# A change to a kernel

A Trainium2 kernel in raw Bass. Each change is traced through the code before it is run; then its result is given, and at the end why.

## The inputs

From the reference program:

~~~python
kernel_name = 'mk_gnn_ffn_d1_gnn_r32_de2da1'
~~~

The reference program's inputs, by name, type and shape:

~~~text
x: float32 [3125, 256]
src: int32 [53125]
dst: int32 [53125]
L0_gnn_W_proj1: float32 [256, 256]
L0_gnn_b_proj1: float32 [256]
L0_gnn_W_l1: float32 [256, 256]
L0_gnn_b_l1: float32 [256]
L0_gnn_W_r1: float32 [256, 256]
L0_gnn_W_proj2: float32 [256, 256]
L0_gnn_b_proj2: float32 [256]
L0_gnn_W_l2: float32 [256, 256]
L0_gnn_b_l2: float32 [256]
L0_gnn_W_r2: float32 [256, 256]
L0_ffn_W_fx: float32 [256, 512]
L0_ffn_b_fx: float32 [512]
L0_ffn_W_x: float32 [256, 512]
L0_ffn_b_x: float32 [512]
L0_ffn_W_slice: float32 [64, 64]
L0_ffn_b_slice: float32 [64]
L0_ffn_W_q: float32 [64, 64]
L0_ffn_W_k: float32 [64, 64]
L0_ffn_W_v: float32 [64, 64]
L0_ffn_W_out: float32 [512, 256]
L0_ffn_b_out: float32 [256]
L0_ffn_temperature: float32 [1, 8, 1, 1]
~~~

## The kernel

This version passes the check below. Parts that the changes do not touch are left out, as marked.

~~~python
from contextlib import ExitStack
import concourse.bass as bass
from concourse import mybir
ALU = mybir.AluOpType
ACT = mybir.ActivationFunctionType
AX_X = mybir.AxisListType.X
F32 = mybir.dt.float32
F16 = mybir.dt.float16
I32 = mybir.dt.int32
U32 = mybir.dt.uint32
P = 128
C = 256
KC = C // P
class Chain:
# ... lines 15 to 20 left out
    def loop(self, passes, per):
        self.done = passes * per
        self.start, self.per = self.n, per
    def end(self, passes):
        assert self.n == self.start + self.per, (self.n - self.start, self.per)
        self.n, self.done = self.start + passes * self.per, 0
def kernel_body(nc, x, src, dst, Wp1, bp1, Wl1, bl1, Wr1, Wp2, bp2, Wl2, bl2, Wr2,
                        W_fx, b_fx, W_xT, b_xT, W_slice, b_slice, W_q, W_k, W_v, W_out, b_out,
                        temperature, out):
    N = x.shape[0]
    E = src.shape[0]
    TN = 125
    T = N // TN
    D5 = 5
    Q = N // D5
# ... lines 36 to 38 left out
    KEYS = T * D5
    CT = 4
    CN = CT * TN
    CH = T // CT
    H, G = temperature.shape[1], W_slice.shape[1]
    D = W_slice.shape[0]
# ... lines 45 to 47 left out
    assert T * TN == N and Q * D5 == N and ROW * TN == E and CH * CT + 1 == T and TN == 5 * T
    assert C == 2 * P and H * G == 4 * P and D == 64 and G == 64
    SUB = 4
    GC = CN // D5 // SUB
    GROUPS = CH * GC + TN // D5 // SUB + 1
    assert GC * SUB * D5 == CN and (GROUPS - 1) * SUB + 1 == Q and GC == T
    OH_SLOT = [q % 3 for q in range(GC - 1)] + [1]
    OH_AGE = [4, 2, 4] + [3] * (GC - 4) + [2]
# ... lines 56 to 63 stand in the diff
    RG = 5
    ROUNDS = ROW // RG
    GT = 5
    assert ROUNDS * RG == ROW and E % N == 0 and T % GT == 0
    g_sum_dram = nc.dram_tensor("g_sum_scratch", (T, TN, 2 * C), F32, kind="Internal").ap()
    g_y_dram = nc.dram_tensor("g_y_scratch", (N, 2 * C), F16, kind="Internal").ap()
# ... lines 70 to 73 left out
    xp_dram = nc.dram_tensor("xp_scratch", (N, 2 * C), F16, kind="Internal").ap()
    x1_dram = nc.dram_tensor("x1_scratch", (T, TN, C), F32, kind="Internal").ap()
    cnt_dram = nc.dram_tensor("cnt_scratch", (N,), F32, kind="Internal").ap()
# ... lines 77 to 79 left out
    with ExitStack() as ctx:
        def sb(name, shape, dt=F32):
            return ctx.enter_context(nc.sbuf_tensor(name, shape, dt))
        def sem(name):
            return ctx.enter_context(nc.semaphore(name))
        adj = sb("adj", [P, T, N + 1], F16)
        adj_words = T * (N + 1) // 2
        y = sb("y", [P, T, 2 * C], F16)
        ps = ctx.enter_context(nc.psum_tensor("ps", [P, 8, 512], F32))
# ... lines 89 to 97 left out
        key_t = sb("key_t", [P, Q + 3], F16)
        low_t = sb("low_t", [P, Q + 3], F16)
# ... lines 100 to 156 left out
        cnt = r.take([TN, T])
# ... lines 158 to 175 left out
        y_half = r.take([TN, 2, 2 * C], F16)
# ... lines 177 to 185 left out
        iota_low = r.take([P, P, 2], F16)
        iota_key = r.take([P, KEYS, 2], F16)
        oh_low = r.take([P, 3 * SUB // 2, P, 2], F16)
        oh_key = r.take([P, 3 * SUB // 2, KEYS, 2], F16)
# ... lines 190 to 210 left out
        f_ones_row = r.take([1, TN])
# ... lines 212 to 231 left out
        wo = r.take([D, H, C])
        bo = r.take([1, C])
# ... lines 234 to 248 left out
        osT = r.take([D, HG])
        t_sb = r.take([P, PAIRS, C])
        w_st = r.take([P, 2, PAIRS, TN])
# ... lines 252 to 254 left out
        consts, dve_consts = sem("consts"), sem("dve_consts")
# ... lines 256 to 259 left out
        keys_ready, turned, tables_ready = sem("keys_ready"), sem("turned"), sem("tables_ready")
        rt_row, rt_done, rt_ready, fold_done, fold_ready, fold_stored = (sem(n) for n in (
            "rt_row", "rt_done", "rt_ready", "fold_done", "fold_ready", "fold_stored"))
        cnt_out, cnt_in, rcnt_ready = sem("cnt_out"), sem("cnt_in"), sem("rcnt_ready")
        cnt_rows_ready, total_done, covered_ready = sem("cnt_rows_ready"), sem("total_done"), sem("covered_ready")
# ... lines 265 to 270 left out
        oh_ready, built, stored = sem("oh_ready"), sem("built"), sem("adj_stored")
# ... lines 272 to 296 left out
        w_st_ready, out_done, out_ready = sem("w_st_ready"), sem("out_done"), sem("out_ready")
# ... lines 298 to 300 left out
        def _(sp):
            def load_x(t, par):
                sp.dma_start(x_in[:, par, :], x_t[bass.ds(t, 1)].rearrange("a p c -> p (a c)")).then_inc(x_loaded[par], 16)
            def store_xr(n, par):
                sp.wait_ge(xr_ready[0], n + 1)
                sp.dma_start(xr_dram[bass.ds(n, 1)].rearrange("a p c -> p (a c)"), xr_o[:, par, :]).then_inc(xr_stored[0][par], 16)
            def load_layer(Wp, Wr, Wl, bp, bl, done):
# ... lines 308 to 310 left out
                sp.dma_start(bias_l[:, :], bl.rearrange("(a c) -> a c", a=1).to_broadcast([P, C])).then_inc(done, 16)
# ... lines 312 to 327 left out
            def load_and_store(i, par):
                t, m = 2 * i + 6 - par, 2 * i + 2 - par
                sp.wait_ge(xn_ready, 2 * i + 5 - par)
                load_x(t, par)
                store_xr(m, par)
            with sp.Fori(0, 2) as i:
                load_and_store(i, 1)
                load_and_store(i, 0)
            sp.wait_ge(fold_ready, 2)
            sp.dma_start(wxs_dram, wxs_o).then_inc(fold_stored, 16)
            sp.dma_start(bxs_dram, bxs_o.rearrange("a h g -> a (h g)")).then_inc(fold_stored, 16)
            with sp.Fori(2, (T - 5) // 2) as i:
                load_and_store(i, 1)
                load_and_store(i, 0)
            for m in range(T - 4, T):
                store_xr(m, m % 2)
            sp.wait_ge(cnt_rows_ready, 1)
            sp.dma_start(cnt_dram.rearrange("(p c) -> p c", c=T), cnt).then_inc(cnt_out, 16)
            sp.wait_ge(cnt_out, 16)
            sp.dma_start(rcnt[0:TN, :], cnt_dram.rearrange("(t p) -> p t", p=TN), allow_slow_non_contiguous=True).then_inc(cnt_in, 16)
            def load_xr(k, n, j, first, chunk=0):
                if not first:
                    if k == 0:
                        sp.wait_ge(x_turned[1], n - CT + 1)
                    else:
                        sp.wait_ge(x1_stored[j], 16 * chunk)
                sp.dma_start(o_t[:, j, :], (xr_dram, xr2_dram)[k][bass.ds(n, 1)].rearrange("a p c -> p (a c)")).then_inc(xr_loaded[k][j], 16)
# ... lines 355 to 365 left out
            with sp.Fori(1, CH) as ch:
# ... lines 367 to 375 left out
            def load_res(n, j, first):
                if not first:
                    sp.wait_ge(x1_ready, n - CT + 1)
                sp.dma_start(x_res[:, j, :], x_t[bass.ds(n, 1)].rearrange("a p c -> p (a c)")).then_inc(res_loaded[j], 16)
# ... lines 380 to 394 left out
            sp.wait_ge(fold_stored, 32)
            sp.dma_start(wxs, wxs_dram).then_inc(slice_w_in, 16)
            sp.dma_start(bxs, bxs_dram).then_inc(slice_w_in, 16)
            def load_f(t, j, first):
                if not first:
                    sp.wait_ge(f_xn_ready, t - R + 1)
                sp.dma_start(f_in[:, j, :], x1_dram[bass.ds(t, 1)].rearrange("a p c -> p (a c)")).then_inc(f_loaded[j], 16)
# ... lines 402 to 408 left out
            sp.dma_start(wo, W_out.rearrange("(h d) c -> d h c", d=D)).then_inc(mid_w_in, 16)
            sp.dma_start(bo, b_out.rearrange("(a c) -> a c", a=1)).then_inc(mid_w_in, 16)
# ... lines 411 to 415 left out
            def load_out(t, par, first):
                if not first:
                    sp.wait_ge(out_ready, t - 1)
                sp.dma_start(y_in[:, par, :], x1_dram[bass.ds(t, 1)].rearrange("a p c -> p (a c)")).then_inc(out_in[par], 16)
# ... lines 420 to 426 left out
        def _(pool):
# ... lines 428 to 430 left out
            pool.iota(thr, [[T, TN]], base=0, channel_multiplier=0, **small).then_inc(consts, 1)
            pool.iota(base5, [[D5, 5]], base=0, channel_multiplier=T, **small)
            pool.iota(own, [[1, T]], base=0, channel_multiplier=T, **small).then_inc(consts, 1)
            pool.affine_select(out=ident[:, :], in_=ones, compare_op=ALU.is_equal, fill=0.0, base=0,
                               pattern=[[-1, P]], channel_multiplier=1).then_inc(consts, 1)
            pool.iota(iota_low, [[1, P], [0, 2]], base=0, channel_multiplier=0, **small)
            pool.iota(iota_key, [[1, KEYS], [0, 2]], base=1, channel_multiplier=0, **small)
            pool.memset(key_t[:, Q:Q + 3], 0.0)
            pool.memset(eps, EPS_LN)
            pool.memset(low_t[:, Q:Q + 3], 0.0).then_inc(consts, 1)
            pool.wait_ge(r0_ready, 1)
            pool.indirect_dma_start(picked, None, dst.rearrange("(p k) -> p k", k=ROW),
                                    bass.IndirectOffsetOnAxis(ap=r0_i.bitcast(U32), axis=0)).then_inc(row_in, 16)
            dst_1, src_1 = dst.rearrange("(e a) -> e a", a=1), src.rearrange("(e a) -> e a", a=1)
            pool.wait_ge(start_ready, 1)
            pool.indirect_dma_start(coarse, None, dst_1,
                                    bass.IndirectOffsetOnAxis(ap=start_i.bitcast(U32), axis=0)).then_inc(coarse_in, 16)
            pool.wait_ge(fine_ready, 1)
            for i in range(5):
                at = bass.IndirectOffsetOnAxis(ap=start5_i[:, i, 0:1].bitcast(U32), axis=0)
# ... lines 451 to 459 left out
            pool.wait_ge(covered_ready, 1)
            is_covered = pool.value_load(covered[0:1, 0:1], min_val=0, max_val=1)
            with pool.If(is_covered == 1):
# ... lines 463 to 468 stand in the diff
                general_tables(0)
                pool.dma_start(g_y_dram.rearrange("(t p) c -> p t c", p=TN), y[0:TN, :, :]).then_inc(g_y_out, 16)
                pool.iota(g_node, [[TN, T]], base=0, channel_multiplier=1, **small).then_inc(g_node_ready, 1)
                pieces = dst.rearrange("(s n) -> s n", n=N)
                pool.dma_start(g_all_i, pieces[0:1].to_broadcast([TN, N])).then_inc(g_all_in, 16)
                with pool.Fori(1, E // N) as s_:
                    pool.wait_ge(g_all_used, s_)
                    pool.dma_start(g_all_i, pieces[bass.ds(s_, 1)].to_broadcast([TN, N])).then_inc(g_all_in, 16)
                pool.wait_ge(g_y_out, 16)
            pool.nop()
            def general_gathers(k):
                table = g_y_dram if k == 0 else xp_dram
                def sweep(s_):
                    chunk = (T // GT) * k + s_
                    def group(i, slot):
                        u = ROW * chunk + RG * i + slot
                        pool.wait_ge(g_free, u + 2)
                        pool.wait_ge(g_idx_ready, u + 2 * k + 2)
                        pool.tensor_copy(g_idx[:, (slot + 1) % RG, 0:1], g_src[:, bass.ds(RG * i + slot + 1, 1)]
                                         ).then_inc(g_idx_ready, 1)
                        pool.indirect_dma_start(g_rows[:, slot, :], None, table,
                                                bass.IndirectOffsetOnAxis(ap=g_idx[:, slot, 0:1].bitcast(U32), axis=0)
                                                ).then_inc(g_in[slot], 16)
                    with pool.Fori(0, ROUNDS) as i:
                        for slot in range(RG):
                            group(i, slot)
                    pool.wait_ge(g_sum_ready, chunk + 1)
                    pool.dma_start(g_sum_dram[bass.ds(GT * s_, GT)].rearrange("t p c -> p t c"), g_sum).then_inc(g_sum_out, 16)
                with pool.If(is_covered == 1):
                    pool.nop()
                with pool.Else():
                    if k:
                        pool.wait_ge(stored, GROUPS)
# ... lines 502 to 518 left out
            def store_2(n, par, half=True):
                pool.wait_ge(lo_ready[1], n + 1)
                pool.dma_start(xp_t[bass.ds(n, 1)].rearrange("a p c -> p (a c)"),
                               y_half[:, par, :] if half else y[0:TN, LAST, :]).then_inc(y_half_stored[par], 16)
                pool.wait_ge(xr_ready[1], n + 1)
                pool.dma_start(xr2_dram[bass.ds(n, 1)].rearrange("a p c -> p (a c)"), xr_o[:, par, :]).then_inc(xr_stored[1][par], 16)
# ... lines 525 to 536 left out
            def store_x1(n, j):
                pool.wait_ge(stats2_ready, n + 1)
                pool.dma_start(x1_dram[bass.ds(n, 1)].rearrange("a p c -> p (a c)"), o_t[:, j, :]).then_inc(x1_stored[j], 16)
# ... lines 540 to 554 left out
            def quotient(t, j, first):
# ... lines 556 to 558 left out
                pool.tensor_tensor(f_w[:, j, :].rearrange("p (h g) -> p h g", h=H), f_e[:, j, :].rearrange("p (h g) -> p h g", h=H),
                                   f_rs[:, j, :].unsqueeze(2).to_broadcast([TN, H, G]), ALU.mult).then_inc(fw_ready, 1)
# ... lines 561 to 566 left out
            def store_out(t, par):
                pool.wait_ge(out_ready, t + 1)
                pool.dma_start(out_t[bass.ds(t, 1)].rearrange("a p c -> p (a c)"), y_o[:, par, :]).then_inc(out_stored[par], 16)
# ... lines 570 to 576 left out
        def _(pe):
# ... lines 578 to 584 left out
            def project(k, n, par):
                pe.wait_ge(hT_ready[k], n + 1)
                if not isinstance(n, int) or n >= 1:
# ... lines 588 to 593 left out
                if not isinstance(n, int) or n >= 1:
# ... lines 595 to 598 left out
            def times_wl(k, n, par):
                pe.wait_ge(xpT_ready[k], n + 1)
                if not isinstance(n, int) or n >= 1:
# ... lines 602 to 605 left out
            def front(n, par):
                if not isinstance(n, int) or n < T:
                    turn(0, n, xn[:, par, :])
                if not isinstance(n, int) or n >= 2:
# ... lines 610 to 615 stand in the diff
            front(0, 0)
            pe.wait_ge(weights_in, 16 * 5)
            for n in range(1, 5):
                front(n, n % 2)
            pe.wait_ge(fold_in, 16 * 5)
            for kc in range(KC):
                for h in range(H):
                    last = pe.matmul(ps[:, kc, h * G:(h + 1) * G], wxT[:, h, kc * P:(kc + 1) * P], wsl, start=True, stop=True)
            for h in range(H):
                last = pe.matmul(ps[0:1, 2, h * G:(h + 1) * G], bxT[:, h:h + 1], wsl, start=True, stop=True)
# ... lines 626 to 629 left out
            for n in range(5, 8):
                front(n, n % 2)
            pe.wait_ge(fold_ready, 2)
            for i in range(5):
                pe.wait_ge(keys_ready, i + 1)
                if i >= 3:
                    pe.wait_ge(tables_ready, 2 * (i - 2))
# ... lines 637 to 665 stand in the diff
                    pe.wait_ge(sq_done[k], n - 1)
                if k == 0 and not general:
                    pe.wait_ge(stored, GC * ch + -(-T * (j + 1) // SUB) if not isinstance(n, int) or n < LAST else GROUPS)
                if general:
                    pe.wait_ge(g_sum_in[j], 16 * (ch + 1 + k * (CH + (j == 0))))
                    pe.matmul(ps[0:TN, j % 2, :], ident[0:TN, 0:TN], g_ring[0:TN, j, :], start=True, stop=True).then_inc(agg_done[k], 1)
                for t in range(T):
                    if not general:
                        if k == 1 and isinstance(n, int) and n == 0:
# ... lines 675 to 677 left out
                                pe.wait_ge(y_in2[t // 8], 16)
                        last = pe.matmul(ps[0:TN, j % 2, :], adj[0:TN, t, bass.ds(TN * n, TN)], y[0:TN, t, :],
                                         start=(t == 0), stop=(t == LAST))
                        if t == LAST:
# ... lines 682 to 689 stand in the diff
                            s = T * j + t
                            if s % SUB == 0 and s // SUB < groups:
                                count(GC * ch + LEAD + s // SUB, LEAD + s // SUB)
                            if nexts and t == TURN_AT:
                                turn(1, CT * (ch - 1) + j, o_t[:, j, :])
                            if nexts and t == PROJECT_AT:
                                project(1, CT * (ch - 1) + j, j % 2)
                            if nexts and t == WL_AT:
                                times_wl(1, CT * (ch - 1) + j, j % 2)
                        sum_tile(0, ch, j, general, steps)
                chunk(0, GC, False)
                pe.wait_ge(w2_in, 16 * 5)
                chunk(1, GC, True)
                with pe.Fori(2, CH - 1) as ch:
                    chunk(ch, GC, True)
                chunk(CH - 1, GROUPS - GC * (CH - 1) - LEAD, True)
# ... lines 706 to 730 left out
            def general_sweeps(k):
                def sweep(s_):
                    chunk = (T // GT) * k + s_
                    def group(i, slot, first=False, final=False):
                        pe.wait_ge(g_in[slot], 16 * (ROUNDS * chunk + i + 1))
                        pe.wait_ge(g_oh_ready, ROW * chunk + RG * i + slot + 1)
# ... lines 737 to 776 left out
            def logits(t, j):
# ... lines 778 to 780 left out
                to = ps[0:TN, 4 if j % 2 == 0 else 7, :]
                for kc in range(KC):
                    pe.matmul(to, f_xT[:, j, kc, :], wxs[:, kc, :], start=(kc == 0), stop=False)
                pe.matmul(to, f_ones_row, bxs, start=False, stop=True).then_inc(lg_done, 1)
# ... lines 785 to 832 left out
            for h in range(H):
                hs = slice(h * G, (h + 1) * G)
                last = pe.matmul(ps[0:G, 6, h * D:(h + 1) * D], tokT[:, hs], wv, start=True, stop=True)
# ... lines 836 to 838 left out
            for h in range(H):
                hs = slice(h * G, (h + 1) * G)
                last = pe.matmul(ps[0:G, 7, hs], qT[:, hs], kT[:, hs], start=True, stop=True)
            last.then_inc(mid_pe, 1)
            pe.wait_ge(mid_dve, 6)
            for h in range(H):
                last = pe.transpose(ps[0:G, 4, h * G:(h + 1) * G], a_w[:, h, :], ident[0:G, 0:G])
# ... lines 846 to 848 left out
            for h in range(H):
                last = pe.matmul(ps[0:D, 5, h * G:(h + 1) * G], v_sb[:, h * D:(h + 1) * D], aT[:, h * G:(h + 1) * G],
                                 start=True, stop=True)
            last.then_inc(mid_pe, 1)
            pe.wait_ge(mid_dve, 8)
# ... lines 854 to 860 stand in the diff
                if not first:
# ... lines 862 to 869 stand in the diff
            outputs(2, 0, False)
            with pe.Fori(0, (T - 3) // 2) as i:
                outputs(2 * i + 3, 1, False)
                outputs(2 * i + 4, 0, False)
        @block.scalar
        def _(act):
# ... lines 876 to 878 left out
            def turned_x(k, n, par):
                act.wait_ge(x_turned[k], n + 1)
                if not isinstance(n, int) or n >= 2:
                    act.wait_ge(xr_done[k], n - 1)
                act.activation(hT[:, par].rearrange("p k n -> p (k n)"), ps[:, 4, 0:KC * TN], ACT.Copy).then_inc(hT_ready[k], 1)
            def projected(k, n, par):
                act.wait_ge(xpT_done[k], n + 1)
                if not isinstance(n, int) or n >= 2:
# ... lines 887 to 890 left out
            def high(k, n, to):
                act.wait_ge(y_done[k], n + 1)
                act.activation(to, ps[0:TN, 6, 0:C], ACT.Copy).then_inc(hi_ready[k], 1)
            def table(i, at, to):
                act.wait_ge(turned, i + 1)
                act.activation(to[:, 0:Q].rearrange("e (p i) -> e i p", i=5)[:, i, :], ps[:, i % 3, at:at + TN],
                               ACT.Copy).then_inc(tables_ready, 1)
            def front(n, par):
                if not isinstance(n, int) or n < T:
                    turned_x(0, n, par)
                if not isinstance(n, int) or n >= 2:
                    high(0, n - 2, y[0:TN, bass.ds(n - 2, 1), 0:C].rearrange("p a c -> p (a c)"))
                if not isinstance(n, int) or n + 2 < T:
# ... lines 904 to 909 stand in the diff
            std_of(1, 1)
            for n in range(8):
                front(n, n % 2)
            for i in range(5):
# ... lines 914 to 933 stand in the diff
            def norms(k, ch, tiles):
                act.wait_ge(sq_done[k], CT * ch + tiles)
                act.activation(nrm[:, 0:tiles], ss[:, 0:tiles], ACT.Sqrt).then_inc(nrm_ready[k], 1)
            def half_high(n, par, stores):
# ... lines 938 to 958 stand in the diff
                            turned_x(1, CT * (ch - 1) + j, j % 2)
                        if nexts and t == PROJECT_AT:
                            projected(1, CT * (ch - 1) + j, j % 2)
                        if nexts and t == WL_AT:
                            half_high(CT * (ch - 1) + j, j % 2, 2 * (ch - 1) + j // 2)
            chunk(0, GC, False)
            act.wait_ge(xr_done[0], T)
            act.wait_ge(w2_in, 16 * 5)
            chunk(1, GC, True)
            with act.Fori(2, CH - 1) as ch:
                chunk(ch, GC, True)
            chunk(CH - 1, GROUPS - GC * (CH - 1) - LEAD, True)
# ... lines 971 to 1003 left out
            def f_turned(t, j):
# ... lines 1005 to 1007 left out
                act.activation(f_xT[:, j].rearrange("p k n -> p (k n)"), ps[:, 5, 0:KC * TN], ACT.Copy).then_inc(f_xT_ready, 1)
# ... lines 1009 to 1011 left out
            def w_turned(t):
                act.wait_ge(wT_done, t + 1)
                act.activation(w_tr[:, :, bass.ds(TN * t, TN)], ps[:, 6, 0:PAIRS * TN].rearrange("p (k n) -> p k n", k=PAIRS),
                               ACT.Copy).then_inc(wT_ready, 1)
# ... lines 1016 to 1032 left out
            act.activation(sT[:, 0, :], ps[:, 4, :], ACT.Copy).then_inc(mid_act, 1)
            act.wait_ge(mid_pe, 3)
            act.activation(qT, ps[0:D, 4, :], ACT.Copy).then_inc(mid_act, 1)
            act.wait_ge(mid_pe, 5)
            act.activation(v_sb, ps[0:G, 6, :], ACT.Copy).then_inc(mid_act, 1)
# ... lines 1038 to 1040 left out
        def _(dve):
            c = Chain(dve, dve_steps)
            def later(n, m):
                return not isinstance(n, int) or n >= m
# ... lines 1045 to 1053 left out
            def norm_x(n, par):
                dve.wait_ge(std_ready, n + 1)
                if later(n, 1):
                    dve.wait_ge(xn_ready, n)
                c.link(dve.reciprocal(rstd, std[:, par:par + 1]))
                if later(n, 2):
                    dve.wait_ge(x_turned[0], n - 1)
                dve.tensor_scalar(xn[:, par, :], x_in[:, par, :], mv[:, par, 0:1], rstd, ALU.subtract, ALU.mult).then_inc(xn_ready, 1)
            def low(k, n, half):
                dve.wait_ge(hi_ready[k], n + 1)
                dve.tensor_tensor(half[:, C:2 * C], ps[0:TN, 6, 0:C], half[:, 0:C], ALU.subtract).then_inc(lo_ready[k], 1)
            def add_bias(k, n, par, stores):
                dve.wait_ge(xr_done[k], n + 1)
                if later(n, 2):
                    dve.wait_ge(xr_stored[k][par], 16 * stores)
                dve.tensor_tensor(xr_o[:, par, :], ps[0:TN, 7, 0:C], bias_l[0:TN, :], ALU.add).then_inc(xr_ready[k], 1)
            def front(n, par, loads):
                if not isinstance(n, int) or n + 1 < T:
                    norm_x(n + 1, 1 - par)
                if not isinstance(n, int) or n + 2 < T:
                    row_stats_x(n + 2, par, loads)
                if later(n, 2):
                    low(0, n - 2, y[0:TN, bass.ds(n - 2, 1), :].rearrange("p a c -> p (a c)"))
                if not isinstance(n, int) or n + 2 < T:
# ... lines 1078 to 1083 stand in the diff
            dve.tensor_scalar(step, thr, rowmax, None, ALU.is_gt).then_inc(step_ready, 1)
            row_stats_x(0, 0, 1)
            row_moments(0, 0)
            dve.wait_ge(r0_done, 1)
# ... lines 1088 to 1093 left out
            front(0, 0, 2)
            front(1, 1, 2)
# ... lines 1096 to 1101 left out
            front(2, 0, 3)
            front(3, 1, 3)
# ... lines 1104 to 1106 left out
            dve.tensor_copy(rtemp_row, rtemp.unsqueeze(2).to_broadcast([1, H, G])).then_inc(rt_row, 1)
# ... lines 1108 to 1114 left out
            front(4, 0, 4)
            front(5, 1, 4)
            dve.wait_ge(fold_done, 1)
            dve.wait_ge(rt_done, 1)
            dve.tensor_copy(rtemp_all, ps[:, 3, :]).then_inc(rt_ready, 1)
            dve.wait_ge(rt_ready, 1)
# ... lines 1121 to 1123 left out
            c.link(dve.tensor_tensor(bxs_t, ps[0:1, 2, :].rearrange("p (h g) -> p h g", h=H),
                                     bsl.unsqueeze(1).to_broadcast([1, H, G]), ALU.add))
            dve.tensor_tensor(bxs_o, bxs_t, rtemp_row, ALU.mult).then_inc(fold_ready, 1)
            front(6, 0, 5)
            for i in range(5):
# ... lines 1129 to 1135 left out
                c.link(dve.scalar_tensor_tensor(out=valid[:, i], in0=dl[:, i], scalar=float(D5), in1=ge0[:, i],
                                                op0=ALU.is_lt, op1=ALU.mult))
                c.link(dve.scalar_tensor_tensor(out=pair_f[:, i], in0=hi_i[:, i], scalar=float(D5), in1=dl[:, i],
                                                op0=ALU.mult, op1=ALU.add))
# ... lines 1140 to 1161 stand in the diff
            dve.wait_ge(rcnt_ready, 1)
            is_covered = dve.value_load(covered[0:1, 0:1], min_val=0, max_val=1)
            def general_one_hots(k):
                def sweep(s_):
                    chunk, rel = (T // GT) * k + s_, (T // GT + 1) * k + s_
                    def group(i, slot):
                        kk = RG * i + slot
                        dve.wait_ge(g_rel_ready, rel + 1)
                        dve.wait_ge(g_free, ROW * chunk + kk + 1)
                        dve.tensor_scalar(g_oh[:, slot, :], g_iota, g_rel[:, bass.ds(kk, 1)], None, ALU.is_equal).then_inc(g_oh_ready, 1)
                    with dve.Fori(0, ROUNDS) as i:
                        for slot in range(RG):
                            group(i, slot)
# ... lines 1175 to 1177 left out
                    if not isinstance(chunk, int) or chunk > 0:
                        dve.wait_ge(g_sum_out, 16 * chunk)
                    dve.tensor_copy(g_sum, ps[0:TN, 0:GT, :]).then_inc(g_sum_ready, 1)
                if k:
                    dve.wait_ge(g_rel_ready, T // GT + 1)
                    dve.wait_ge(stored, GROUPS)
# ... lines 1184 to 1189 left out
                with dve.Fori(1, T // GT) as s_:
# ... lines 1191 to 1193 left out
            with dve.Else():
# ... lines 1195 to 1199 left out
                with dve.Fori(0, E // N) as s_:
                    g.loop(s_, T + 1)
# ... lines 1202 to 1204 left out
                    for t in range(T):
                        g.link(dve.tensor_scalar(g_eq, g_all, g_node[:, t:t + 1], None, ALU.is_equal, ALU.add,
                                                 accum_out=g_part[:, t:t + 1]))
                    g.link(dve.tensor_tensor(g_cnt, g_cnt, g_part, ALU.add))
                g.end(E // N)
                g.link(dve.tensor_scalar(g_cnt, g_cnt, 1.0, None, ALU.max))
                g.link(dve.reciprocal(rcnt[0:TN, :], g_cnt))
# ... lines 1212 to 1228 stand in the diff
                for half in range(KC):
                    last = dve.scalar_tensor_tensor(out=o_t[:, j, :], in0=ps[0:TN, j % 2, half * C:(half + 1) * C],
                                                    scalar=rcnt[0:TN, bass.ds(n, 1)], in1=o_t[:, j, :],
# ... lines 1232 to 1248 left out
                if k == 1:
                    row_stats(ch, tiles - 1)
            def row_stats(ch, j):
# ... lines 1252 to 1277 stand in the diff
            dve.wait_ge(w2_in, 16 * 5)
            chunk(1, GC, True)
            with dve.Fori(2, CH - 1) as ch:
                c.loop(ch - 2, CT + 2)
                chunk(ch, GC, True)
# ... lines 1283 to 1288 stand in the diff
                if 2 <= p:
                    low(1, n - 2, y_half[:, p % 2, :])
                if p <= CT:
                    add_bias(1, n - 1, (p - 1) % 2, (n - 1) // 2)
# ... lines 1293 to 1295 left out
            add_bias(1, LAST, 0, LAST // 2)
            low(1, LAST, y[0:TN, LAST, :])
# ... lines 1298 to 1310 left out
            with dve.Fori(1, CH) as ch:
                c.loop(ch - 1, CT + 2)
                chunk_2(ch)
            c.end(CH - 1)
# ... lines 1315 to 1330 left out
            def normed(t, j, first, loads):
# ... lines 1332 to 1334 left out
                dve.tensor_scalar(f_xn[:, j, 0:C], f_in[:, j, :], mean2[:, bass.ds(t, 1)],
                                  rstd2[:, bass.ds(t, 1)], ALU.subtract, ALU.mult).then_inc(f_xn_ready, 1)
            def softmax(t, j, first):
                bank = ps[0:TN, 4 if j % 2 == 0 else 7, :].rearrange("p (h g) -> p h g", h=H)
# ... lines 1339 to 1343 left out
                dve.tensor_tensor(e, bank, f_mx[:, j, :].unsqueeze(2).to_broadcast([TN, H, G]), ALU.subtract).then_inc(sub_ready, 1)
# ... lines 1345 to 1382 left out
            dve.tensor_tensor(a_e, sc, am.unsqueeze(2).to_broadcast([G, H, G]), ALU.subtract).then_inc(mid_dve, 1)
# ... lines 1384 to 1386 left out
            dve.tensor_tensor(a_w, a_e, a_r.unsqueeze(2).to_broadcast([G, H, G]), ALU.mult).then_inc(mid_dve, 1)
            dve.wait_ge(mid_pe, 7)
            dve.tensor_copy(aT, ps[0:G, 4, :]).then_inc(mid_dve, 1)
            dve.wait_ge(mid_pe, 8)
            dve.tensor_copy(osT, ps[0:D, 5, :]).then_inc(mid_dve, 1)
            dve.wait_ge(mid_pe, 9)
            for b in range(2):
                dve.tensor_copy(t_sb[:, 2 * b:2 * b + 2, :].rearrange("p k c -> p (k c)"), ps[:, 6 + b, :]).then_inc(mid_dve, 1)
            def stage(t, par, first):
                if not first:
                    dve.wait_ge(out_done, t - 1)
                dve.tensor_copy(w_st[:, par], w_tr[:, :, bass.ds(TN * t, TN)]).then_inc(w_st_ready, 1)
            def finish(t, par, stores, loads):
                dve.wait_ge(out_done, t + 1)
# ... lines 1401 to 1441 left out
~~~

## The check

Each version is built for the chip and then run in the instruction-level simulator with its race detector on. The run must end, and the outputs must be finite and agree with the reference within bounds. A version can fail by a data race, a semaphore race, a deadlock, NaN or inf, wrong values, a read of memory that it has not written, or a refusal by the build. The simulator fills memory that was never written with NaN and refuses most reads of bytes that still belong to an earlier tile.

## Change 1, to the kernel above

~~~diff
--- before.py
+++ after.py
@@ -56,8 +56,10 @@
     BANK = [2 + q % 2 for q in range(GC)]
     BANK_AGE = [1, 3] + [2] * (GC - 2)
     LEAD = 10
-    TURN_AT, PROJECT_AT, WL_AT = 8, 14, 20
+    TURN_AT, PROJECT_AT, WL_AT = 14, 18, 23
     LAST_AT = [8, 12, 16, 21]
+    EARLY = T - 6
+    EARLY_GROUPS = {n: [g for g in range(LEAD) if g * (T + 2 - EARLY) // LEAD == n - EARLY] for n in range(EARLY, T + 2)}
     HG = H * G
     PAIRS = HG // P
     R = 4
@@ -463,6 +465,7 @@
                 pool.nop()
             with pool.Else():
                 pool.wait_ge(lo_ready[0], T)
+                pool.wait_ge(stored, LEAD)
                 pool.wait_ge(cnt_out, 16)
                 pool.wait_ge(fold_stored, 32)
                 pool.wait_ge(total_done, 1)
@@ -610,6 +613,16 @@
                     times_wl(0, n - 2, par)
                 if not isinstance(n, int) or 1 <= n <= T:
                     project(0, n - 1, 1 - par)
+            def count(g, q):
+                q %= GC
+                bank, slot = BANK[q], OH_SLOT[q]
+                pe.wait_ge(oh_ready, g + 1)
+                if not isinstance(g, int) or g >= BANK_AGE[q]:
+                    pe.wait_ge(stored, g - BANK_AGE[q] + 1)
+                for a in range(SUB):
+                    last = pe.matmul(ps[:, bank, a * KEYS:(a + 1) * KEYS], oh_low[:, slot * 2 + a // 2, :, a % 2],
+                                     oh_key[:, slot * 2 + a // 2, :, a % 2], start=True, stop=True)
+                last.then_inc(built, 1)
             pe.wait_ge(consts, 3)
             pe.wait_ge(step_ready, 1)
             pe.matmul(ps[0:TN, 3, 0:1], step, ones[0:TN, 0:1], start=True, stop=True).then_inc(r0_done, 1)
@@ -637,29 +650,21 @@
                 pe.transpose(ps[:, i % 3, 0:TN], key_f[:, i, :], ident[0:TN, 0:TN])
                 pe.transpose(ps[:, i % 3, P:P + TN], low_f[:, i, :], ident[0:TN, 0:TN]).then_inc(turned, 1)
                 front(8 + i, i % 2)
-            with pe.Fori(0, (T - 13) // 2) as i:
+            with pe.Fori(0, (EARLY - 13) // 2) as i:
                 front(2 * i + 13, 1)
                 front(2 * i + 14, 0)
-            for n in range(T, T + 2):
-                front(n, n % 2)
             pe.wait_ge(rt_ready, 1)
             pe.wait_ge(cnt_rows_ready, 1)
             pe.matmul(ps[0:1, 3, 0:1], cnt_row, ones[0:TN, 0:1], start=True, stop=True).then_inc(total_done, 1)
             pe.wait_ge(covered_ready, 1)
             pe.wait_ge(tables_ready, 10)
+            for n in range(EARLY, T + 2):
+                front(n, n % 2)
+                for g in EARLY_GROUPS[n]:
+                    count(g, g)
             pe.wait_ge(lo_ready[0], T)
             pe.wait_ge(xr_ready[0], T)
             is_covered = pe.value_load(covered[0:1, 0:1], min_val=0, max_val=1)
-            def count(g, q):
-                q %= GC
-                bank, slot = BANK[q], OH_SLOT[q]
-                pe.wait_ge(oh_ready, g + 1)
-                if not isinstance(g, int) or g >= BANK_AGE[q]:
-                    pe.wait_ge(stored, g - BANK_AGE[q] + 1)
-                for a in range(SUB):
-                    last = pe.matmul(ps[:, bank, a * KEYS:(a + 1) * KEYS], oh_low[:, slot * 2 + a // 2, :, a % 2],
-                                     oh_key[:, slot * 2 + a // 2, :, a % 2], start=True, stop=True)
-                last.then_inc(built, 1)
             def sum_tile(k, ch, j, general, steps):
                 n = CT * ch + j
                 if not isinstance(n, int) or n >= 2:
@@ -682,8 +687,6 @@
                             last.then_inc(agg_done[k], 1)
                     steps(t)
             def layer_1(general):
-                for g in range(LEAD):
-                    count(g, g)
                 def chunk(ch, groups, nexts):
                     for j in range(CT):
                         def steps(t):
@@ -854,7 +857,9 @@
             for h in range(H):
                 k = h // 2
                 to = ps[(h % 2) * G:(h % 2 + 1) * G, 6 + k // 2, (k % 2) * C:(k % 2 + 1) * C]
-                last = pe.matmul(to, osT[:, h * G:(h + 1) * G], wo[:, h, :], start=True, stop=True)
+                last = pe.matmul(to, osT[:, h * G:(h + 1) * G], wo[:, h, :], start=True, stop=h > 0)
+                if h == 0:
+                    pe.matmul(to, f_ones_row[:, 0:G], bo, start=False, stop=True)
             last.then_inc(mid_pe, 1)
             def outputs(t, par, first):
                 pe.wait_ge(w_st_ready, t + 1)
@@ -862,8 +867,8 @@
                     pe.wait_ge(out_ready, t - 1)
                 to = ps[0:TN, par, 0:C]
                 for k in range(PAIRS):
-                    pe.matmul(to, w_st[:, par, k, :], t_sb[:, k, :], start=(k == 0), stop=False)
-                pe.matmul(to, f_ones_row, bo, start=False, stop=True).then_inc(out_done, 1)
+                    last = pe.matmul(to, w_st[:, par, k, :], t_sb[:, k, :], start=(k == 0), stop=(k == PAIRS - 1))
+                last.then_inc(out_done, 1)
             pe.wait_ge(mid_dve, 10)
             outputs(0, 0, True)
             outputs(1, 1, True)
@@ -904,6 +909,15 @@
                     std_of(n + 2, par)
                 if not isinstance(n, int) or 1 <= n <= T:
                     projected(0, n - 1, 1 - par)
+            def store_counts(g, q):
+                act.wait_ge(built, g + 1)
+                if isinstance(g, int) and g == GROUPS - 1:
+                    act.activation(adj[:, :, N - D5:N], ps[:, BANK[q % GC], 0:KEYS].rearrange("p (s d) -> p s d", s=T),
+                                   ACT.Copy).then_inc(stored, 1)
+                    return
+                act.activation(adj[:, :, bass.ds(g * SUB * D5, SUB * D5)].rearrange("p s (q d) -> p q s d", q=SUB),
+                               ps[:, BANK[q % GC], 0:SUB * KEYS].rearrange("p (q s d) -> p q s d", q=SUB, s=T),
+                               ACT.Copy).then_inc(stored, 1)
             act.wait_ge(consts, 4)
             act.wait_ge(weights_in, 16 * 5)
             std_of(0, 0)
@@ -914,20 +928,17 @@
                 table(i, 0, key_t)
                 table(i, P, low_t)
                 front(8 + i, i % 2)
-            with act.Fori(0, (T - 15) // 2) as i:
+            with act.Fori(0, (EARLY - 13) // 2) as i:
                 front(2 * i + 13, 1)
                 front(2 * i + 14, 0)
-            for n in range(T - 2, T + 2):
+            act.wait_ge(cnt_out, 16)
+            act.wait_ge(fold_stored, 32)
+            act.wait_ge(total_done, 1)
+            act.wait_ge(rt_ready, 1)
+            for n in range(EARLY, T + 2):
                 front(n, n % 2)
-            def store_counts(g, q):
-                act.wait_ge(built, g + 1)
-                if isinstance(g, int) and g == GROUPS - 1:
-                    act.activation(adj[:, :, N - D5:N], ps[:, BANK[q % GC], 0:KEYS].rearrange("p (s d) -> p s d", s=T),
-                                   ACT.Copy).then_inc(stored, 1)
-                    return
-                act.activation(adj[:, :, bass.ds(g * SUB * D5, SUB * D5)].rearrange("p s (q d) -> p q s d", q=SUB),
-                               ps[:, BANK[q % GC], 0:SUB * KEYS].rearrange("p (q s d) -> p q s d", q=SUB, s=T),
-                               ACT.Copy).then_inc(stored, 1)
+                for g in EARLY_GROUPS[n]:
+                    store_counts(g, g)
             def squares(k, n, j):
                 act.wait_ge(o_ready[k], n + 1)
                 act.activation(ps[0:TN, j % 2, 0:C], o_t[:, j, :], ACT.Square, accum_out=ss[:, j:j + 1]).then_inc(sq_done[k], 1)
@@ -938,21 +949,15 @@
                 if not isinstance(n, int) or n >= 2:
                     act.wait_ge(y_half_stored[par], 16 * stores)
                 high(1, n, y_half[:, par, 0:C])
-            act.wait_ge(cnt_out, 16)
-            act.wait_ge(fold_stored, 32)
-            act.wait_ge(total_done, 1)
-            act.wait_ge(rt_ready, 1)
-            for g in range(LEAD):
-                store_counts(g, g)
             def chunk(ch, groups, nexts):
                 for j in range(CT):
                     for t in range(T):
                         s = T * j + t
                         if s % SUB == 0 and s // SUB < groups:
                             store_counts(GC * ch + LEAD + s // SUB, LEAD + s // SUB)
-                        if t == 3 and j > 0:
+                        if t == 7 and j > 0:
                             squares(0, CT * ch + j - 1, j - 1)
-                        if t == 3 and j == 0 and nexts:
+                        if t == 7 and j == 0 and nexts:
                             squares(0, CT * ch - 1, CT - 1)
                             norms(0, ch - 1, CT)
                         if nexts and t == TURN_AT:
@@ -1078,6 +1083,17 @@
                     row_moments(n + 2, par)
                 if not isinstance(n, int) or 1 <= n <= T:
                     add_bias(0, n - 1, 1 - par, loads - 3 + par)
+            def one_hots(g, q):
+                q %= GC
+                if later(g, OH_AGE[q]):
+                    dve.wait_ge(built, g - OH_AGE[q] + 1)
+                pairs = slice(OH_SLOT[q] * 2, OH_SLOT[q] * 2 + 2)
+                tile0 = g * SUB
+                to = [P, 2, P, 2], [P, 2, KEYS, 2]
+                one = [tab[:, bass.ds(tile0, SUB)].rearrange("p (a k) -> p a k", k=2).unsqueeze(2).to_broadcast(shape)
+                       for tab, shape in zip((low_t, key_t), to)]
+                dve.tensor_tensor(oh_low[:, pairs], iota_low.unsqueeze(1).to_broadcast(to[0]), one[0], ALU.is_equal)
+                dve.tensor_tensor(oh_key[:, pairs], iota_key.unsqueeze(1).to_broadcast(to[1]), one[1], ALU.is_equal).then_inc(oh_ready, 1)
             dve.wait_ge(consts, 2)
             dve.wait_ge(rows_in, 16)
             c.link(dve.tensor_copy(rowmax, rows[:, ROW - 1:ROW]))
@@ -1140,22 +1156,25 @@
                 dve.scalar_tensor_tensor(out=key_f[:, i], in0=pair_f[:, i], scalar=1.0, in1=valid[:, i],
                                          op0=ALU.add, op1=ALU.mult).then_inc(keys_ready, 1)
                 front(7 + i, (7 + i) % 2, (7 + i + 2) // 2 + 1)
-            front(12, 0, 8)
-            with dve.Fori(0, (T - 15) // 2) as i:
-                c.loop(i, 4)
-                front(2 * i + 13, 1, i + 8)
-                front(2 * i + 14, 0, i + 9)
-            c.end((T - 15) // 2)
-            for n in range(T - 2, T + 2):
-                front(n, n % 2, (n + 2) // 2 + 1)
-            for i in range(5):
                 for d in range(D5):
                     col = D5 * i + d
                     c.link(dve.tensor_scalar(junk2, win_f[:, i], own[:, col:col + 1], None, ALU.is_equal, ALU.add,
                                              accum_out=cnt[:, col:col + 1]))
             dve.tensor_reduce(cnt_row, cnt, AX_X, ALU.add).then_inc(cnt_rows_ready, 1)
+            front(12, 0, 8)
+            with dve.Fori(0, (EARLY - 13) // 2) as i:
+                c.loop(i, 4)
+                front(2 * i + 13, 1, i + 8)
+                front(2 * i + 14, 0, i + 9)
+            c.end((EARLY - 13) // 2)
             dve.wait_ge(total_done, 1)
             dve.tensor_scalar(covered[0:1, 0:1], ps[0:1, 3, 0:1], float(E), None, ALU.is_equal).then_inc(covered_ready, 1)
+            dve.wait_ge(consts, 4)
+            dve.wait_ge(tables_ready, 10)
+            for n in range(EARLY, T + 2):
+                front(n, n % 2, (n + 2) // 2 + 1)
+                for g in EARLY_GROUPS[n]:
+                    one_hots(g, g)
             dve.wait_ge(cnt_in, 16)
             c.link(dve.tensor_scalar(rcnt[0:TN, :], rcnt[0:TN, :], 1.0, None, ALU.max))
             dve.reciprocal(rcnt[0:TN, :], rcnt[0:TN, :]).then_inc(rcnt_ready, 1)
@@ -1212,17 +1231,6 @@
                 dve.wait_ge(g_iota_ready, 1)
                 general_one_hots(0)
             dve.nop()
-            def one_hots(g, q):
-                q %= GC
-                if later(g, OH_AGE[q]):
-                    dve.wait_ge(built, g - OH_AGE[q] + 1)
-                pairs = slice(OH_SLOT[q] * 2, OH_SLOT[q] * 2 + 2)
-                tile0 = g * SUB
-                to = [P, 2, P, 2], [P, 2, KEYS, 2]
-                one = [tab[:, bass.ds(tile0, SUB)].rearrange("p (a k) -> p a k", k=2).unsqueeze(2).to_broadcast(shape)
-                       for tab, shape in zip((low_t, key_t), to)]
-                dve.tensor_tensor(oh_low[:, pairs], iota_low.unsqueeze(1).to_broadcast(to[0]), one[0], ALU.is_equal)
-                dve.tensor_tensor(oh_key[:, pairs], iota_key.unsqueeze(1).to_broadcast(to[1]), one[1], ALU.is_equal).then_inc(oh_ready, 1)
             def combine(k, ch, j, n):
                 dve.wait_ge(agg_done[k], n + 1)
                 dve.wait_ge(xr_loaded[k][j], 16 * (ch + 1))
@@ -1252,26 +1260,23 @@
                 dve.wait_ge(x1_ready, CT * ch + j + 1)
                 dve.bn_stats(stats2[0:TN, bass.ds(CT * ch + j, 1), :].rearrange("p a b -> p (a b)"),
                              o_t[:, j, :]).then_inc(stats2_ready, 1)
-            dve.wait_ge(consts, 4)
-            dve.wait_ge(tables_ready, 10)
-            for g in range(LEAD):
-                one_hots(g, g)
             def chunk(ch, groups, nexts):
                 for j in range(CT):
                     for t in range(T):
                         s = T * j + t
                         if s % SUB == 0 and s // SUB < groups:
                             one_hots(GC * ch + LEAD + s // SUB, LEAD + s // SUB)
-                        if t == 1 and j > 0:
+                        before = CT * (ch - 1) + j - 1
+                        if nexts and t == 3 and (j > 0 or later(ch, 2)):
+                            add_bias(1, before, (j - 1) % 2, 2 * (ch - 1) + (j - 1) // 2)
+                        if nexts and t == 9 and (j > 0 or later(ch, 2)):
+                            low(1, before, y_half[:, (j - 1) % 2, :])
+                        if t == 11 and j > 0:
                             combine(0, ch, j - 1, CT * ch + j - 1)
-                        if t == 1 and j == 0 and nexts:
+                        if t == 11 and j == 0 and nexts:
                             combine(0, ch - 1, CT - 1, CT * ch - 1)
-                        if t == 5 and j == 0 and nexts:
+                        if t == 17 and j == 0 and nexts:
                             finish(0, ch - 1, CT)
-                        if nexts and t == PROJECT_AT + 3:
-                            add_bias(1, CT * (ch - 1) + j, j % 2, 2 * (ch - 1) + j // 2)
-                        if nexts and t == WL_AT + 3:
-                            low(1, CT * (ch - 1) + j, y_half[:, j % 2, :])
             chunk(0, GC, False)
             dve.wait_ge(xr_stored[0][0], 16 * (T // 2 + 1))
             dve.wait_ge(xr_stored[0][1], 16 * (T // 2))
@@ -1283,6 +1288,8 @@
             c.end(CH - 3)
             chunk(CH - 1, GROUPS - GC * (CH - 1) - LEAD, True)
             combine(0, CH - 1, CT - 1, CT * CH - 1)
+            add_bias(1, CT * (CH - 1) - 1, 1, CT * (CH - 1) // 2 - 1)
+            low(1, CT * (CH - 1) - 1, y_half[:, 1, :])
             finish(0, CH - 1, CT)
             for p in range(1, CT + 2):
                 n = CT * (CH - 1) + p
~~~

### Trace

1. The diff, hunk by hunk.
 - Constants: TURN_AT, PROJECT_AT and WL_AT move; EARLY and EARLY_GROUPS are new.
 - Pool: `pool.wait_ge(stored, LEAD)` in the general branch.
 - PE: `count` moves up (banks 2/3, oh_ready, stored, built).
 - PE: the front loop is shortened, total_done/covered_ready/tables_ready go before the last fronts, and ten counts are interleaved.
 - PE: the LEAD counts leave layer_1.
 - PE: bias `bo` moves from `outputs` into the `to` products (banks 6/7).
 - ACT: `store_counts` moves up; the front loop is shortened; waits on cnt_out, fold_stored, total_done and rt_ready go ahead of the last fronts; ten stores are interleaved.
 - ACT: the old wait block goes; squares/norms move from t=3 to t=7.
 - DVE: `one_hots` moves up; the cnt sums move into the key loop; covered comes before the last fronts; ten one-hots are interleaved.
 - DVE: combine, finish, add_bias(1) and low(1) get new positions, with two tail calls after the last chunk.

2. Constants. `TN == 5 * T` with TN = 125 gives T = 25, N = 3125, Q = 625, KEYS = 125, CH = 6, GC = 25, GROUPS = 6*25 + 6 + 1 = 157. EARLY = 19. `g * (T + 2 - EARLY) // LEAD` is g*8//10: g = 0..9 gives 0,0,1,2,3,4,4,5,6,7. So n=19 has groups 0,1; 20 has 2; 21 has 3; 22 has 4; 23 has 5,6; 24 has 7; 25 has 8; 26 has 9. Each group appears once, in ascending order, on all three engines. Closed.

3. Front ranges. PE: `Fori(0, (EARLY - 13) // 2)` is 3 trips, n = 13..18, then 19..26 in Python. ACT and DVE have the same 3 trips and tail. DVE load counts: `(n + 2) // 2 + 1` at n = 19 is 11, and the loop form i+8 at i = 3 is 11; at n = 20 both forms give 12. No front is lost or repeated.

4. Does moving covered early starve PE or DVE? PE after front(18) waits rt_ready (DVE, before its front(6)) and cnt_rows_ready (DVE, now before front(12)), then increments total_done. DVE after front(18) waits total_done. DVE front(18) runs norm_x(19), low(0,16) and add_bias(0,17); these need PE's times_wl(0,16) and project(0,17), both in PE front(18). No cycle between these two. The total goes to bank 3, whose earlier reader `dve.tensor_copy(rtemp_all, ps[:, 3, :])` is behind rt_ready; the first count into bank 3 (g=1) is behind covered_ready. Closed.

5. ACT's new waits. After front(18) ACT now does:
`act.wait_ge(cnt_out, 16)`, `act.wait_ge(fold_stored, 32)`, `act.wait_ge(total_done, 1)`, `act.wait_ge(rt_ready, 1)`, and only then fronts 19..26. In the earlier version the cnt_out wait came after all fronts. Who increments cnt_out, and after what? The printed increment is on SP:
`sp.dma_start(cnt_dram.rearrange("(p c) -> p c", c=T), cnt).then_inc(cnt_out, 16)`.
No hunk touches SP. fold_stored is issued between SP's two load loops and needs only fold_ready 2, which DVE gives before front(6), so it is not the concern. total_done comes by step 4.

6. SP's order ahead of cnt_out. The loop `sp.Fori(2, (T - 5) // 2)` runs i = 2..9. Each half waits `xn_ready >= 2*i+5-par`, then store_xr(2*i+2-par). At i = 9, par 0: xn_ready >= 23 and store_xr(20). Next:
`for m in range(T - 4, T): store_xr(m, m % 2)` is m = 21, 22, 23, 24, each with `sp.wait_ge(xr_ready[0], n + 1)`. The last needs xr_ready[0] >= 25. Only then come `sp.wait_ge(cnt_rows_ready, 1)` and the cnt_out DMA. An SP wait holds the instructions behind it on that queue, so the DMA is not issued before xr_ready[0] is 25.

7. Can xr_ready[0] reach 25 while ACT stands before front(19)? It is incremented by DVE's add_bias(0, n-1) in front(n), so 25 needs front(25), where `dve.wait_ge(xr_done[k], n + 1)` needs xr_done[0] >= 25. The producer is PE's project(0, 24), in PE front(25), behind `pe.wait_ge(hT_ready[k], n + 1)`, that is hT_ready[0] >= 25. hT_ready[0] comes from ACT's turned_x(0, 24), in ACT front(24). ACT front(24) is behind the cnt_out wait. The cycle is closed:
ACT cnt_out -> SP store_xr(24) -> DVE add_bias(0,24) -> PE project(0,24) -> ACT turned_x(0,24) -> ACT cnt_out.

8. Where each engine halts. ACT's fronts 13..18 give hT_ready[0] = 19 (tiles 0..18), std_ready up to tile 20 and hi_ready up to tile 16. PE front(19): turn(0,19), times_wl(0,17), then project(0,18) with hT_ready >= 19, which is met; xpT of tile 18 is copied by ACT's `projected(0, 18, ..)` in front(19), not reached. DVE front(19): norm_x(20) needs std_ready 21, which ACT front(18) gives; low(0,17) needs hi_ready 18, from ACT's high(0,17) in front(19). DVE stops there, before add_bias(0,18). So xr_ready[0] stays at 18 (add_bias up to tile 17), far below 25. SP is then held no later than store_xr(18), at xr_ready[0] >= 19. All four stand still.

9. Could another increment save the wait? The printed code has one increment of cnt_out. SP's cnt_in load also waits on it, and Pool only waits on it in the printed lines. The left-out lines lie outside this SP stretch, which is printed without a gap from load_and_store to the cnt_in load. Nothing printed offers an alternative.

10. Could another fault be met earlier? The first one-hots (g=0) follow DVE front(19), which does not finish; the first count and store_counts also come after stalled points. What does run anew is the cnt sums in the key loop: they read win_f[:, i], computed in that trip, and own, whose increment is in `dve.wait_ge(consts, 2)`; they are c.link'ed and only the final reduce follows. The sharing of region bytes by junk2 and cnt is in left-out lines, so a clash there cannot be read off.

11. Remaining places. bo added for h=0: f_ones_row[:, 0:G] is [1,64], bo is [1,256], output `to` is 64 partitions by 256 columns in bank 6, legal. The slice weights over g of head 0 would have to sum to 1 for this to equal adding bo once; the softmax in quotient is per head, so that holds. Inside h=0 the bias product follows directly with start=False, before another start in that bank. In layer 1, add_bias(1)/low(1) at the next j's t=3/9 precede project at t=18 and times_wl at 23, and the tail calls cover tile 19 (par 1, stores 9). None of this is reached.

12. Weighing. The cycle of steps 5 to 7 is made of unconditional waits and holds on every schedule; nothing else found is certain. The run is expected to stop with ACT waiting for cnt_out before front(19): a deadlock.

Verdict before the run: it deadlocks (chance of passing: 3 in 100).

### Result

The version deadlocked.

~~~text
DeadlockException: Deadlock detected!
simulate(): machine quiescent with 23 timeline(s) still parked — deadlock:
  core 0 I-10130: parked on SemWait { wait: SyncWait { sync_type: semaphore, id: 175, ant_name: Some("xr_ready0"), wait_mode: sem_ge_reg, wait_value: None, wait_reg: Some("SP_tmp_156") }, receive_overhead_ns: 0 }
  core 0 I-10164: parked on SemWait { wait: SyncWait { sync_type: semaphore, id: 182, ant_name: Some("lo_ready1"), wait_mode: sem_ge_reg, wait_value: None, wait_reg: Some("Pool_tmp_686") }, receive_overhead_ns: 8 }
  core 0 I-1419: parked on SemWait { wait: SyncWait { sync_type: semaphore, id: 156, ant_name: Some("oh_ready"), wait_mode: sem_ge_imm, wait_value: Some(1), wait_reg: None }, receive_overhead_ns: 29 }
  core 0 I-6673: parked on SemWait { wait: SyncWait { sync_type: semaphore, id: 126, ant_name: Some("cnt_out"), wait_mode: sem_ge_imm, wait_value: Some(16), wait_reg: None }, receive_overhead_ns: 4 }
[cut]
~~~

## Trying a fix

Steps 5 to 8 found this. The `cnt_out` wait for 16 is ACT's before front(19); the register-valued `xr_ready0` wait is SP's in its store loop, at tile 18; `oh_ready` 1 is PE's first count. The cnt DMA must precede that store, so moving it behind the whole loop would fail.

~~~diff
--- before.py
+++ after.py
@@ -339,11 +339,14 @@
             sp.dma_start(wxs_dram, wxs_o).then_inc(fold_stored, 16)
             sp.dma_start(bxs_dram, bxs_o.rearrange("a h g -> a (h g)")).then_inc(fold_stored, 16)
-            with sp.Fori(2, (T - 5) // 2) as i:
+            with sp.Fori(2, 5) as i:
+                load_and_store(i, 1)
+                load_and_store(i, 0)
+            sp.wait_ge(cnt_rows_ready, 1)
+            sp.dma_start(cnt_dram.rearrange("(p c) -> p c", c=T), cnt).then_inc(cnt_out, 16)
+            with sp.Fori(5, (T - 5) // 2) as i:
                 load_and_store(i, 1)
                 load_and_store(i, 0)
             for m in range(T - 4, T):
                 store_xr(m, m % 2)
-            sp.wait_ge(cnt_rows_ready, 1)
-            sp.dma_start(cnt_dram.rearrange("(p c) -> p c", c=T), cnt).then_inc(cnt_out, 16)
             sp.wait_ge(cnt_out, 16)
             sp.dma_start(rcnt[0:TN, :], cnt_dram.rearrange("(t p) -> p t", p=TN), allow_slow_non_contiguous=True).then_inc(cnt_in, 16)
~~~

The loop part i = 2..4 needs xn_ready 13 and xr_ready 11, both given by DVE's front(11), and loads x up to tile 14, enough to reach cnt_rows_ready. The count DMA then needs nothing from ACT's fronts 19 to 26. The cnt_in load keeps its place and its wait. The remaining risk is an overlap in left-out allocations, or a fault in the new layer 1 order, that the deadlock hid. Chance of passing: 86 in 100.

The patched version passed the check.

The run confirms that the cycle is gone and that the changed order of layer 1 and the moved bias pass the check; the patched version was not run on a chip. It cures the fault and keeps the whole change. It gives up no overlap that the code shows: the next x load, tile 15, waits for `xn_ready` >= 14, which DVE gives in front(12), after `cnt_rows_ready`. No other printed place needs the same mend.

## Why change 1 failed

The rule comes from the code: a queue held at a wait does not issue the instructions behind it, so a moved wait must not hold back work that stands ahead of its own increment. In the earlier kernel the same ACT wait stood after all fronts, so SP could finish its stores first.

The waits are real semaphore waits, so a chip would hang too (not run); the Trainium skill's page on debugging hangs lists unsatisfiable waits as a cause.

The trace in hindsight. The forecast was right. Steps 5 to 8 decided it, and their recounts of 18, 19 and 25 hold.

Step 10 is false in "the first count and store_counts also come after stalled points" as to the count. PE likely finishes front(19), since `hT_ready[0]` is 19, and reaches the count's own wait, which fits the printed wait on `oh_ready`.

Pool's park on `lo_ready1` indicates that the coverage branch was passed, which supports step 4. Step 11's claim that the weights sum to 1 rested partly on left-out softmax lines. The patched version keeps that bias change and passes, so it is sound within the check's bounds.

To carry over. When a wait is moved earlier on one engine, or the increment it waits for is moved later, find the queue that issues its increment and list every wait ahead of that increment. Check that none needs, directly or through another engine, work which that wait holds back.
